# A change to a kernel

A Trainium2 kernel in raw Bass. Each change is traced through the code before it is run; then its result is given, and at the end why.

## The inputs

From the reference program:

~~~python
kernel_name = 'mk_adj_preln_d1_adj_r2_d83e45'
_drawn_inputs = setup_inputs
def setup_inputs(seed: int=0):
    np.random.seed(seed)
    _w = jnp.asarray
    def _rec_inputs():
        import jax
        import jax.numpy as jnp
        _gk = jax.random.key(seed)
        x = -0.0005207 + 1.001 * jax.random.normal(jax.random.fold_in(_gk, 1), (16, 512, 128), jnp.float32)
        _a = jax.random.bernoulli(jax.random.fold_in(_gk, 2), 0.015625, (16, 512, 512))
        _a = jnp.logical_or(_a, jnp.swapaxes(_a, -1, -2))
        _a = jnp.logical_or(_a, jnp.eye(512, dtype=bool))
        _af = _a.astype(jnp.float32)
        _af = _af * jax.random.uniform(jax.random.fold_in(_gk, 3), (16, 512, 512), jnp.float32, 0.05, 1)
        adj = _af
        return (x, adj)
    x, adj = _rec_inputs()
    def _L0_gnn_setup():
        import jax, jax.numpy as jnp
        import numpy as np
        B, N, F = (8, 512, 128)
        OUT, REL = (128, 16)
        NADJ = 7
        key = jax.random.key(seed)
        k0, k1, k2, k3, k4 = jax.random.split(key, 5)
        features = jax.random.normal(k0, (B, N, F), dtype=jnp.float32)
        A1 = jax.random.uniform(k1, (B, N, N), dtype=jnp.float32)
        A2 = jax.random.uniform(k2, (B, N, N), dtype=jnp.float32)
        W = jax.random.normal(k3, (NADJ, F + REL, OUT), dtype=jnp.float32) * 0.05
        W_edges = jnp.ones((NADJ, REL), dtype=jnp.float32)
        b = jax.random.uniform(k4, (N, OUT), dtype=jnp.float32, minval=-0.05, maxval=0.05)
        return {'features': features, 'A1': A1, 'A2': A2, 'W': W, 'W_edges': W_edges, 'b': b}
    _L0_gnn_all = _L0_gnn_setup()
    _L0_gnn_in = {k: v for k, v in _L0_gnn_all.items() if k in ('W', 'W_edges', 'b')}
    del _L0_gnn_all
    return {'x': x, 'adj': adj, 'L0_gnn_W': _L0_gnn_in['W'], 'L0_gnn_W_edges': _L0_gnn_in['W_edges'], 'L0_gnn_b': _L0_gnn_in['b']}
def setup_inputs(seed=0):
    import zlib
    import numpy as np
    out = dict(_drawn_inputs(seed))
    spreads = {'L0_gnn_W_edges': (1.0, 0.2)}
    factors = {'L0_gnn_b': 7.198}
    for name, (base, spread) in spreads.items():
        noise = np.random.default_rng([zlib.crc32(name.encode()), seed]).standard_normal(out[name].shape)
        drawn = base * np.exp(spread * noise) if base else spread * noise
        out[name] = jnp.asarray(drawn.astype(out[name].dtype))
    for name, factor in factors.items():
        out[name] = (out[name] * factor).astype(out[name].dtype)
    return out
~~~

## The kernel

This version passes the check below. Parts that the changes do not touch are left out, as marked.

~~~python
from contextlib import ExitStack
import concourse.bass as bass
from concourse import mybir
ALU = mybir.AluOpType
ACT = mybir.ActivationFunctionType
AXIS = mybir.AxisListType
F32 = mybir.dt.float32
F32R = mybir.dt.float32r
EPS = 1e-5
P = 128
H_RELS = (2, 5, 6)
AT_RELS = (3, 4)
A_RELS = (0, 1)
ORDER = H_RELS + AT_RELS + A_RELS
NPROD = len(ORDER)
ORDER_A = A_RELS + AT_RELS
NBEST = NPROD - 1
NH = len(H_RELS)
WHOLE = (0,)
SPLIT = (1, 2, 3)
NS = len(SPLIT)
ND = NS - 1
GROUP = 32
WARM_UP = 9
FIRST = 2
NX = 4
def gnn_kernel(nc: bass.Bass, x: bass.AP, xT: bass.AP, adj: bass.AP, adjT: bass.AP, W: bass.AP,
               W_rel: bass.AP, W_edges: bass.AP, biasT: bass.AP, outT: bass.AP):
    B, N, F = x.shape
    R, FE, O = W.shape
    REL = FE - F
    C = N // P
    assert F == P and O == P and N == C * P and N <= 512 and C * GROUP == P and R == NPROD and B % 2 == 0 and B >= 4
    HALF = C // 2
    HALVES = (slice(0, N // 2), slice(N // 2, N))
    x_dram = x.rearrange("b (c p) f -> b p c f", p=P)
    adj_dram = adj.rearrange("b (c p) m -> b p c m", p=P)
    adjT_dram = adjT.rearrange("b (c p) n -> b p c n", p=P)
    w_dram = W[:, :F, :].rearrange("r f o -> f r o")
    with ExitStack() as ctx:
        def sb(name, shape, dt=F32):
            return ctx.enter_context(nc.sbuf_tensor(name, shape, dt))
        def pair(name, shape, dt=F32):
            return [sb(f"{name}{i}", shape, dt) for i in range(2)]
        def bank(name):
            return ctx.enter_context(nc.psum_tensor(name, [P, 512], F32))
        def sem(name):
            return ctx.enter_context(nc.semaphore(name))
        x_sb = [sb(f"x_sb{i}", [P, C, F]) for i in range(NX)]
        adj_sb = pair("adj_sb", [P, C, N])
        adjT_sb = pair("adjT_sb", [P, C, N])
# ... lines 52 to 61 left out
        gT_hi = sb("gT_hi", [P, N], F32R)
        gT_lo = sb("gT_lo", [P, N], F32R)
        g_hi = sb("g_hi", [P, N], F32R)
        g_lo = sb("g_lo", [P, N], F32R)
        sums = pair("sums", [P, 2, C])
        sum_parts = pair("sum_parts", [P, C, 2, 2, GROUP], F32R)
        sumsT = sb("sumsT", [P, N], F32R)
        x_bias = pair("x_bias", [P, N])
        best = pair("best", [P, N])
        o_sb = pair("o_sb", [P, N])
        stats = sb("stats", [P, C, 6])
        mean_var = pair("mean_var", [P, C, 2])
        std = pair("std", [P, C])
# ... lines 75 to 95 left out
        c_rows = sb("c_rows", [P, O], F32R)
# ... lines 97 to 100 left out
        bank_s = bank_p[2]
        bank_c = bank_p[5]
        bank_of = bank_p + [bank_g]
# ... lines 104 to 107 left out
        adj_in = [sem(f"adj_in{i}") for i in range(2)]
        adjT_in = [sem(f"adjT_in{i}") for i in range(2)]
# ... lines 110 to 148 left out
        alo_ready = sem("alo_ready")
        alo_last_ready = sem("alo_last_ready")
        aThi_ready = sem("aThi_ready")
        aTlo_ready = sem("aTlo_ready")
        aTlo_last_ready = sem("aTlo_last_ready")
        sums_ready = sem("sums_ready")
        parts_hi = sem("parts_hi")
        parts_lo = sem("parts_lo")
        sumsT_psum = sem("sumsT_psum")
        sumsT_ready = sem("sumsT_ready")
        hT_psum = sem("hT_psum")
        hThi_ready = sem("hThi_ready")
        hTlo_ready = sem("hTlo_ready")
        gT_psum = sem("gT_psum")
        gThi_ready = sem("gThi_ready")
        gTlo_ready = sem("gTlo_ready")
        g_psum = sem("g_psum")
        ghi_ready = sem("ghi_ready")
        glo_ready = sem("glo_ready")
        prod_psum = sem("prod_psum")
# ... lines 169 to 174 left out
        def times(b):
            return 16 * ((b + 1) // 2)
        def x_loads(b):
            return 16 * (b // NX + int(b % NX > 0))
        def turns(b):
            return 16 * (b // 2 + 1)
        block = ctx.enter_context(nc.Block())
        @block.sync
        def _(sp):
            def load_x(b):
                q = b % NX
                if b >= NX:
                    sp.wait_ge(h_ready, b - NX + 1)
                    sp.wait_ge(h0_scaled, 1)
                sp.dma_start(x_sb[q][:, :, :], x_dram[b]).then_inc(x_in[q], 16)
            def load_adj(b):
                q = b % 2
                if b >= 2:
                    sp.wait_ge(sums_ready, 2 * (b - 2) + 1)
                    sp.wait_ge(gT_psum, b - 1)
                if b >= 2 + FIRST:
                    sp.wait_ge(alo_ready, (b - 1 - FIRST) * ND)
                    sp.wait_ge(alo_last_ready, b - 1 - FIRST)
                sp.dma_start(adj_sb[q][:, :, :], adj_dram[b]).then_inc(adj_in[q], 16)
            def load_adjT(b):
                q = b % 2
                if b >= 2:
                    sp.wait_ge(sums_ready, 2 * (b - 2) + 2)
                    sp.wait_ge(g_psum, b - 1)
                if b >= 2 + FIRST:
                    sp.wait_ge(aTlo_ready, (b - 1 - FIRST) * ND)
                    sp.wait_ge(aTlo_last_ready, b - 1 - FIRST)
                sp.dma_start(adjT_sb[q][:, :, :], adjT_dram[b]).then_inc(adjT_in[q], 16)
            def load_bias(b):
                q = b % 2
                if b >= 2:
                    sp.wait_ge(out_ready, b - 1)
                sp.dma_start(x_bias[q][:, :], biasT).then_inc(bias_in[q], 16)
            def store(b):
                sp.wait_ge(out_ready, b + 1)
                sp.dma_start(outT[b], o_sb[b % 2][:, :]).then_inc(stored[b % 2], 16)
            sp.dma_start(x_sb[0][:, :HALF, :], x_dram[0][:, :HALF, :]).then_inc(x0_in[0], 16)
            for c in range(C):
                sp.dma_start(adj_sb[0][:, c, :], adj_dram[0][:, c, :]).then_inc(adj0_in[c], 16)
            sp.dma_start(w_edge[:, :], W_edges).then_inc(wrel_in, 16)
            sp.dma_start(w_rel[:, :], W_rel).then_inc(wrel_in, 16)
            for c in range(C):
                sp.dma_start(adjT_sb[0][:, c, :], adjT_dram[0][:, c, :]).then_inc(adjT0_in[c], 16)
                if c == 0:
                    sp.dma_start(w_sb[:, 0:1, :], w_dram[:, 2:3, :]).then_inc(wh_in, 16)
                    sp.dma_start(w_sb[:, 1:3, :], w_dram[:, 5:7, :]).then_inc(wh_in, 16)
                    load_x(1)
            sp.dma_start(w_sb[:, 3:5, :], w_dram[:, 3:5, :]).then_inc(wa_in, 16)
            sp.dma_start(w_sb[:, 5:7, :], w_dram[:, 0:2, :]).then_inc(wa_in, 16)
            load_adj(1)
            load_adjT(1)
            load_x(2)
            load_bias(0)
            load_x(3)
            load_adj(2)
            load_adjT(2)
            load_bias(1)
            for b in range(1, B):
                if b + 3 < B:
                    load_x(b + 3)
                if b + 2 < B:
                    load_adj(b + 2)
                store(b - 1)
                if b + 1 < B:
                    load_bias(b + 1)
                if b + 2 < B:
                    load_adjT(b + 2)
            for i, nodes in enumerate(HALVES):
                sp.wait_ge(last_out_ready, i + 1)
                sp.dma_start(outT[B - 1][:, nodes], o_sb[(B - 1) % 2][:, nodes]).then_inc(last_stored, 16)
            sp.wait_ge(stored[0], turns(B - 2))
            sp.wait_ge(stored[1], turns(B - 3))
            sp.wait_ge(last_stored, 32)
        @block.gpsimd
        def _(pool):
            def part_sums(b):
                q = b % 2
                s = sums[q][:, :, :].rearrange("p d c -> p c d").unsqueeze(3).to_broadcast([P, C, 2, 2])
                pool.wait_ge(sums_ready, 2 * b + 2)
                if b >= 2:
                    pool.wait_ge(sumsT_psum, b - 1)
                for copy in range(2):
                    last = nc.gpsimd.tensor_copy(sum_parts[q][:, :, :, :, 2 * copy], s)
                last.then_inc(parts_hi, 1)
                pool.wait_ge(parts_hi, b + 1)
                for copy in range(2):
                    last = nc.gpsimd.tensor_tensor(sum_parts[q][:, :, :, :, 2 * copy + 1], s,
                                                   sum_parts[q][:, :, :, :, 2 * copy].bitcast(F32), ALU.subtract)
                last.then_inc(parts_lo, 1)
            def add_bias(b):
                q = b % 2
                pool.wait_ge(bias_in[q], turns(b))
                pool.dma_start(x_bias[q][:, :], xT[b], accum_op=ALU.add).then_inc(xb_in[q], 16)
            def finish(b):
                q = b % 2
                pool.wait_ge(xb_in[q], turns(b))
                if b >= 2:
                    pool.wait_ge(stored[q], turns(b - 2))
                pool.wait_ge(best_done, (b + 1) * NBEST)
                nc.gpsimd.tensor_tensor(o_sb[q][:, :], best[q][:, :], x_bias[q][:, :], ALU.add).then_inc(out_ready, 1)
            def split_adj_last(b):
                q = b % 2
                pool.wait_ge(ahi_ready, (b - FIRST + 1) * NS)
                nc.gpsimd.tensor_tensor(a_lo[q][:, ND, :], adj_sb[q][:, C - 1, :], a_hi[q][:, ND, :].bitcast(F32),
                                        ALU.subtract).then_inc(alo_last_ready, 1)
            def split_adjT_last(b):
                q = b % 2
                pool.wait_ge(aThi_ready, (b - FIRST + 1) * NS)
                nc.gpsimd.tensor_tensor(aT_lo[q][:, ND, :], adjT_sb[q][:, C - 1, :], aT_hi[q][:, ND, :].bitcast(F32),
                                        ALU.subtract).then_inc(aTlo_last_ready, 1)
# ... lines 290 to 296 left out
            nc.gpsimd.affine_select(out=blocks[:, :], in_=blocks[:, :], compare_op=ALU.is_ge, fill=0.0,
                                    base=0, pattern=[[-REL, R]], channel_multiplier=1).then_inc(blocks_begun, 1)
            pool.wait_ge(blocks_begun, 2)
            nc.gpsimd.affine_select(out=blocks[:, :], in_=blocks[:, :], compare_op=ALU.is_ge, fill=0.0,
                                    base=REL - 1, pattern=[[REL, R]], channel_multiplier=-1).then_inc(blocks_ready, 1)
            for q in range(2):
                last = nc.gpsimd.memset(sum_parts[q][:, :, :, :, :].bitcast(F32), 0.0)
            last.then_inc(parts_zeroed, 1)
            pool.wait_ge(whi_ready, 1)
            nc.gpsimd.tensor_tensor(w_lo[:, :NH, :], w_sb[:, :NH, :], w_hi[:, :NH, :].bitcast(F32),
                                    ALU.subtract).then_inc(wlo_ready, 1)
            pool.wait_ge(whi_ready, 2)
            nc.gpsimd.tensor_tensor(w_lo[:, NH:NH + 2, :], w_sb[:, NH:NH + 2, :], w_hi[:, NH:NH + 2, :].bitcast(F32),
                                    ALU.subtract).then_inc(wlo_ready, 1)
            pool.wait_ge(parts_zeroed, 1)
            part_sums(0)
            nc.gpsimd.tensor_tensor(w_lo[:, NH + 2:, :], w_sb[:, NH + 2:, :], w_hi[:, NH + 2:, :].bitcast(F32),
                                    ALU.subtract).then_inc(wlo_ready, 1)
            add_bias(0)
            part_sums(1)
            finish(0)
            add_bias(1)
            for b in range(1, B):
                if b >= 2:
                    finish(b - 1)
                if b + 1 < B:
                    pool.wait_ge(hlo_ready, b - FIRST + 2)
                    split_adj_last(b + 1)
                    add_bias(b + 1)
                    split_adjT_last(b + 1)
                    part_sums(b + 1)
        @block.scalar
        def _(act):
            def std_of(b):
                act.wait_ge(aggr_done, b + 1)
                if b >= 2:
                    act.wait_ge(rstd_ready, b - 1)
                nc.scalar.activation(std[b % 2][:, :], mean_var[b % 2][:, :, 1], ACT.Sqrt,
                                     bias=eps[:, :]).then_inc(std_ready, 1)
            def sum_adj(b):
                q = b % 2
                act.wait_ge(adj_in[q], times(b))
                for c in range(C):
                    last = nc.scalar.activation(summed[q][:, 0, c, :], adj_sb[q][:, c, :], ACT.Copy,
                                                accum_out=sums[q][:, 0, c:c + 1])
                last.then_inc(sums_ready, 1)
            def sum_adjT(b):
                q = b % 2
                act.wait_ge(adjT_in[q], times(b))
                for c in range(C):
                    last = nc.scalar.activation(summed[q][:, 1, c, :], adjT_sb[q][:, c, :], ACT.Copy,
                                                accum_out=sums[q][:, 1, c:c + 1])
                last.then_inc(sums_ready, 1)
            def split_adj(b):
                q = b % 2
                act.wait_ge(adj_in[q], times(b))
                if b >= 2 + FIRST:
                    act.wait_ge(gT_psum, b - 1)
                act.wait_ge(parts_lo, b - 1)
                for i, c in enumerate(SPLIT):
                    nc.scalar.activation(a_hi[q][:, i, :], adj_sb[q][:, c, :], ACT.Copy,
                                         accum_out=sums[q][:, 0, c:c + 1]).then_inc(ahi_ready, 1)
                for c in WHOLE:
                    last = nc.scalar.activation(summed[q][:, 0, c, :], adj_sb[q][:, c, :], ACT.Copy,
                                                accum_out=sums[q][:, 0, c:c + 1])
                last.then_inc(sums_ready, 1)
            def split_adjT(b):
                q = b % 2
                act.wait_ge(adjT_in[q], times(b))
                if b >= 2 + FIRST:
                    act.wait_ge(g_psum, b - 1)
                for i, c in enumerate(SPLIT):
                    nc.scalar.activation(aT_hi[q][:, i, :], adjT_sb[q][:, c, :], ACT.Copy,
                                         accum_out=sums[q][:, 1, c:c + 1]).then_inc(aThi_ready, 1)
                for c in WHOLE:
                    last = nc.scalar.activation(summed[q][:, 1, c, :], adjT_sb[q][:, c, :], ACT.Copy,
                                                accum_out=sums[q][:, 1, c:c + 1])
                last.then_inc(sums_ready, 1)
            def make_h(b):
                q = b % 2
                act.wait_ge(shift_ready, b + 1)
                if b >= 2:
                    act.wait_ge(g_psum, b - 1)
                    act.wait_ge(hT_psum, b - 1)
                if b >= 2 + FIRST:
                    act.wait_ge(hlo_ready, b - 1 - FIRST)
                for c in range(C):
                    last = nc.scalar.activation(h[q][:, c, :], x_sb[b % NX][:, c, :], ACT.Relu,
                                                bias=shift[q][:, c:c + 1], scale=rstd[q][:, c:c + 1])
                last.then_inc(h_ready, 1)
                if b < FIRST:
                    return
                act.wait_ge(h_ready, b + 1)
                nc.scalar.activation(h_hi[q][:, :, :], h[q][:, SPLIT[0]:, :], ACT.Copy).then_inc(hhi_ready, 1)
            def split_hT(b):
                act.wait_ge(hT_psum, b + 1)
                if b >= 1:
                    act.wait_ge(prod_psum, (b - 1) * NPROD + NH)
                nc.scalar.activation(hT_hi[:, :], bank_h[:, 0:N], ACT.Copy).then_inc(hThi_ready, 1)
            def split_gT(b):
                act.wait_ge(gT_psum, b + 1)
                if b >= 1:
                    act.wait_ge(prod_psum, b * NPROD - len(A_RELS))
                nc.scalar.activation(gT_hi[:, :], bank_gT[:, 0:N], ACT.Copy).then_inc(gThi_ready, 1)
            def split_g(b):
                act.wait_ge(g_psum, b + 1)
                if b >= 1:
                    act.wait_ge(prod_psum, b * NPROD)
                nc.scalar.activation(g_hi[:, :], bank_g[:, 0:N], ACT.Copy).then_inc(ghi_ready, 1)
            def copy_sumsT(b):
                act.wait_ge(sumsT_psum, b + 1)
                if b >= 1:
                    act.wait_ge(prod_psum, b * NPROD)
                nc.scalar.activation(sumsT[:, :], bank_s[:, 0:N], ACT.Copy).then_inc(sumsT_ready, 1)
            def begin_best(b):
                q = b % 2
                act.wait_ge(prod_psum, b * NPROD + 1)
                if b >= 2:
                    act.wait_ge(out_ready, b - 1)
                nc.scalar.activation(best[q][:, :], bank_of[0][:, 0:N], ACT.Identity,
                                     bias=c_col[:, ORDER[0]:ORDER[0] + 1]).then_inc(best_begun, 1)
            act.dma_start(x_sb[0][:, HALF:, :], x_dram[0][:, HALF:, :]).then_inc(x0_in[1], 16)
            act.wait_ge(ident_ready, 1)
            nc.scalar.activation(table_load[:, :], ident[:, 0:1], ACT.Sqrt)
            act.wait_ge(eps_ready, 1)
            act.wait_ge(half_aggr_done, 1)
            nc.scalar.activation(std[0][:, 0:HALF], mean_var[0][:, 0:HALF, 1], ACT.Sqrt,
                                 bias=eps[:, :]).then_inc(half_std_ready, 1)
# ... lines 425 to 436 left out
            for c in range(C):
                act.wait_ge(adj0_in[c], 16)
                last = nc.scalar.activation(summed[0][:, 0, c, :], adj_sb[0][:, c, :], ACT.Copy,
                                            accum_out=sums[0][:, 0, c:c + 1])
            last.then_inc(sums_ready, 1)
            split_gT(0)
            split_hT(0)
            for c in range(C):
                act.wait_ge(adjT0_in[c], 16)
                last = nc.scalar.activation(summed[0][:, 1, c, :], adjT_sb[0][:, c, :], ACT.Copy,
                                            accum_out=sums[0][:, 1, c:c + 1])
            last.then_inc(sums_ready, 1)
            std_of(1)
            split_g(0)
# ... lines 451 to 457 left out
            for b in range(1, B):
                if 2 <= b < B - 1:
                    split_adj(b + 1)
                if 2 <= b < B - 2:
                    std_of(b + 2)
                split_gT(b)
                split_hT(b)
                if b + 1 < B:
                    make_h(b + 1)
                split_g(b)
                copy_sumsT(b)
                begin_best(b)
                if b == 1:
                    split_adj(b + 1)
                    std_of(b + 2)
                if b + 1 < B:
                    split_adjT(b + 1)
        @block.vector
        def _(dve):
            def variance(b):
                q = b % 2
                for c in range(C):
                    if c == 0:
                        dve.wait_ge(x_in[b % NX], x_loads(b))
                    last = nc.vector.bn_stats(stats[:, c, :], x_sb[b % NX][:, c, :])
                last.then_inc(stats_done, 1)
                dve.wait_ge(stats_done, b + 1)
                if b >= 2:
                    dve.wait_ge(std_ready, b - 1)
                nc.vector.memset(wait_carrier[:, :], 0.0)
                for c in range(C):
                    last = nc.vector.bn_aggr(mean_var[q][:, c, :], stats[:, c, :])
                last.then_inc(aggr_done, 1)
            def first_variance(i, stats_sem, aggr_sem):
                dve.wait_ge(x0_in[i], 16)
                for c in range(i * HALF, (i + 1) * HALF):
                    last = nc.vector.bn_stats(stats[:, c, :], x_sb[0][:, c, :])
                last.then_inc(stats_sem, 1)
                dve.wait_ge(stats_sem, 1)
                nc.vector.memset(wait_carrier[:, :], 0.0)
                for c in range(i * HALF, (i + 1) * HALF):
                    last = nc.vector.bn_aggr(mean_var[0][:, c, :], stats[:, c, :])
                last.then_inc(aggr_sem, 1)
            def first_scale_and_shift(i, std_sem, rstd_sem, shift_sem):
                half = slice(i * HALF, (i + 1) * HALF)
                dve.wait_ge(std_sem, 1)
                nc.vector.reciprocal(rstd[0][:, half], std[0][:, half]).then_inc(rstd_sem, 1)
                dve.wait_ge(rstd_sem, 1)
                nc.vector.scalar_tensor_tensor(out=shift[0][:, half], in0=mean_var[0][:, half, 0], scalar=-1.0,
                                               in1=rstd[0][:, half], op0=ALU.mult, op1=ALU.mult).then_inc(shift_sem, 1)
            def scale_and_shift(b):
                q = b % 2
                dve.wait_ge(std_ready, b + 1)
                if b >= 2:
                    dve.wait_ge(h_ready, b - 1)
                if b == 2:
                    dve.wait_ge(h0_ready, 1)
                nc.vector.reciprocal(rstd[q][:, :], std[q][:, :]).then_inc(rstd_ready, 1)
                dve.wait_ge(rstd_ready, b + 1)
                nc.vector.scalar_tensor_tensor(out=shift[q][:, :], in0=mean_var[q][:, :, 0], scalar=-1.0,
                                               in1=rstd[q][:, :], op0=ALU.mult, op1=ALU.mult).then_inc(shift_ready, 1)
            def split_adj_lo(b):
                q = b % 2
                for i, c in enumerate(SPLIT[:ND]):
                    dve.wait_ge(ahi_ready, (b - FIRST) * NS + i + 1)
                    nc.vector.tensor_tensor(a_lo[q][:, i, :], adj_sb[q][:, c, :], a_hi[q][:, i, :].bitcast(F32),
                                            ALU.subtract).then_inc(alo_ready, 1)
            def split_adjT_lo(b):
                q = b % 2
                for i, c in enumerate(SPLIT[:ND]):
                    dve.wait_ge(aThi_ready, (b - FIRST) * NS + i + 1)
                    nc.vector.tensor_tensor(aT_lo[q][:, i, :], adjT_sb[q][:, c, :], aT_hi[q][:, i, :].bitcast(F32),
                                            ALU.subtract).then_inc(aTlo_ready, 1)
            def split_h_lo(b):
                q = b % 2
                dve.wait_ge(hhi_ready, b - FIRST + 1)
                nc.vector.tensor_tensor(h_lo[q][:, :, :], h[q][:, SPLIT[0]:, :], h_hi[q][:, :, :].bitcast(F32),
                                        ALU.subtract).then_inc(hlo_ready, 1)
            def split_hT_lo(b):
                dve.wait_ge(hThi_ready, b + 1)
                nc.vector.tensor_tensor(hT_lo[:, :], bank_h[:, 0:N], hT_hi[:, :].bitcast(F32),
                                        ALU.subtract).then_inc(hTlo_ready, 1)
            def split_gT_lo(b):
                dve.wait_ge(gThi_ready, b + 1)
                nc.vector.tensor_tensor(gT_lo[:, :], bank_gT[:, 0:N], gT_hi[:, :].bitcast(F32),
                                        ALU.subtract).then_inc(gTlo_ready, 1)
            def split_g_lo(b):
                dve.wait_ge(ghi_ready, b + 1)
                nc.vector.tensor_tensor(g_lo[:, :], bank_g[:, 0:N], g_hi[:, :].bitcast(F32),
                                        ALU.subtract).then_inc(glo_ready, 1)
            def take_best(b, i):
                q = b % 2
                r = ORDER[i]
                if i == 1:
                    dve.wait_ge(best_begun, b + 1)
                else:
                    dve.wait_ge(best_done, b * NBEST + i - 1)
                dve.wait_ge(prod_psum, b * NPROD + i + 1)
                product = bank_of[i][:, 0:N]
                if r in H_RELS:
                    op = nc.vector.scalar_tensor_tensor(out=best[q][:, :], in0=product, scalar=c_col[:, r:r + 1],
                                                        in1=best[q][:, :], op0=ALU.add, op1=ALU.max)
                else:
                    op = nc.vector.tensor_tensor(best[q][:, :], product, best[q][:, :], ALU.max)
                op.then_inc(best_done, 1)
# ... lines 563 to 596 left out
            nc.vector.tensor_tensor(c_rest[:, :], bank_c[:, P:2 * P], c_hi[:, :].bitcast(F32),
                                    ALU.subtract).then_inc(c_step, 1)
            dve.wait_ge(masks_ready, 1)
            dve.wait_ge(c_step, 2)
# ... lines 601 to 614 left out
            split_g_lo(1)
            variance(3)
            take_best(1, 1)
            take_best(1, 2)
            split_adj_lo(2)
            scale_and_shift(3)
            for i in range(NH, NPROD):
                take_best(1, i)
            for b in range(2, B):
                if b + 2 < B:
                    variance(b + 2)
                split_adjT_lo(b)
                split_gT_lo(b)
                split_hT_lo(b)
                if b + 2 < B:
                    scale_and_shift(b + 2)
                if b + 1 < B:
                    split_adj_lo(b + 1)
                    split_h_lo(b + 1)
                split_g_lo(b)
                for i in range(1, NPROD - int(b == B - 1)):
                    take_best(b, i)
            b, q = B - 1, (B - 1) % 2
            dve.wait_ge(xb_in[q], turns(B - 1))
            dve.wait_ge(stored[q], turns(b - 2))
            dve.wait_ge(best_done, B * NBEST - 1)
            for i, nodes in enumerate(HALVES):
                dve.wait_ge(prod_psum, B * NPROD + i)
                nc.vector.tensor_tensor(best[q][:, nodes], last_banks[i][:, nodes], best[q][:, nodes],
                                        ALU.max).then_inc(best_done, 1)
# ... lines 645 to 648 left out
        def _(pe):
            def turn_h(b):
                pe.wait_ge(h_ready, b + 1)
                if b >= 1:
                    pe.wait_ge(best_done, (b - 1) * NBEST + 1)
                for c in range(C):
                    last = nc.tensor.transpose(bank_h[:, c * P:(c + 1) * P], h[b % 2][:, c, :], ident[:, :])
                last.then_inc(hT_psum, 1)
            def turn_sums(b):
                pe.wait_ge(parts_lo, b + 1)
                if b >= 1:
                    pe.wait_ge(best_done, (b - 1) * NBEST + 2)
                for c in range(C):
                    last = nc.tensor.matmul(bank_s[:, c * P:(c + 1) * P],
                                            sum_parts[b % 2][:, c, :, :, :].rearrange("p d g k -> p (d g k)"),
                                            ident_r[:, :], start=True, stop=True)
                last.then_inc(sumsT_psum, 1)
            def aggregate_T_first():
                for c in range(C):
                    pe.wait_ge(adj0_in[c], 16)
                    if c < HALF:
                        pe.wait_ge(half_h_ready, c + 1)
                    elif c < C - 1:
                        pe.wait_ge(h_ready, 1)
                    else:
                        pe.wait_ge(h0_ready, 1)
                    last = nc.tensor.matmul(bank_gT[:, 0:N], h[0][:, c, :], adj_sb[0][:, c, :],
                                            start=(c == 0), stop=(c == C - 1))
                last.then_inc(gT_psum, 1)
            def aggregate_first():
                for c in range(C):
                    pe.wait_ge(adjT0_in[c], 16)
                    last = nc.tensor.matmul(bank_g[:, 0:N], h[0][:, c, :], adjT_sb[0][:, c, :],
                                            start=(c == 0), stop=(c == C - 1))
                last.then_inc(g_psum, 1)
            def aggregate_T_whole(b):
                q = b % 2
                pe.wait_ge(h_ready, b + 1)
                pe.wait_ge(adj_in[q], times(b))
                pe.wait_ge(gTlo_ready, b)
                for c in range(C):
                    last = nc.tensor.matmul(bank_gT[:, 0:N], h[q][:, c, :], adj_sb[q][:, c, :],
                                            start=(c == 0), stop=(c == C - 1))
                last.then_inc(gT_psum, 1)
            def aggregate_whole(b):
                q = b % 2
                pe.wait_ge(adjT_in[q], times(b))
                pe.wait_ge(best_done, b * NBEST)
                for c in range(C):
                    last = nc.tensor.matmul(bank_g[:, 0:N], h[q][:, c, :], adjT_sb[q][:, c, :],
                                            start=(c == 0), stop=(c == C - 1))
                last.then_inc(g_psum, 1)
            def aggregate_T(b):
# ... lines 702 to 713 left out
                for i in range(NS):
                    if i < ND:
                        pe.wait_ge(alo_ready, (b - FIRST) * ND + i + 1)
                    else:
                        pe.wait_ge(alo_last_ready, b - FIRST + 1)
                    last = nc.tensor.matmul(bank_gT[:, 0:N], h_hi[q][:, i, :], a_lo[q][:, i, :],
                                            start=False, stop=(i == NS - 1))
                last.then_inc(gT_psum, 1)
            def aggregate(b):
                q = b % 2
                pe.wait_ge(adjT_in[q], times(b))
                pe.wait_ge(best_done, b * NBEST)
                for c in WHOLE:
                    nc.tensor.matmul(bank_g[:, 0:N], h[q][:, c, :], adjT_sb[q][:, c, :],
                                     start=(c == WHOLE[0]), stop=False)
                for i in range(NS):
                    pe.wait_ge(aThi_ready, (b - FIRST) * NS + i + 1)
                    nc.tensor.matmul(bank_g[:, 0:N], h_hi[q][:, i, :], aT_hi[q][:, i, :], start=False, stop=False)
                    nc.tensor.matmul(bank_g[:, 0:N], h_lo[q][:, i, :], aT_hi[q][:, i, :], start=False, stop=False)
                for i in range(NS):
                    if i < ND:
                        pe.wait_ge(aTlo_ready, (b - FIRST) * ND + i + 1)
                    else:
                        pe.wait_ge(aTlo_last_ready, b - FIRST + 1)
                    last = nc.tensor.matmul(bank_g[:, 0:N], h_hi[q][:, i, :], aT_lo[q][:, i, :],
                                            start=False, stop=(i == NS - 1))
                last.then_inc(g_psum, 1)
            def begin_products(b):
                pe.wait_ge(sumsT_ready, b + 1)
                pe.wait_ge(crow_ready, 1)
                pe.wait_ge(glo_ready, b + 1)
                for i in range(NH, NPROD - int(b == B - 1)):
                    add_sums(i, bank_of[i], start=True)
                if b == B - 1:
                    pe.wait_ge(best_begun, B)
                    for nodes, to in zip(HALVES, last_banks):
                        add_sums(NPROD - 1, to, nodes, start=True)
            def add_sums(i, to, nodes=slice(0, N), start=False, stop=False):
                group = ORDER_A.index(ORDER[i])
                rows = slice(group * GROUP, (group + 1) * GROUP)
                return nc.tensor.matmul(to[:, nodes], c_rows[rows, :], sumsT[rows, nodes], start=start, stop=stop)
            def passes(i, dst, nodes=slice(0, N), start=False, stop=False):
                r = ORDER[i]
                if r in H_RELS:
                    hi, lo = hT_hi, hT_lo
                elif r in AT_RELS:
                    hi, lo = gT_hi, gT_lo
                else:
                    hi, lo = g_hi, g_lo
                nc.tensor.matmul(dst, w_hi[:, i, :], hi[:, nodes], start=start, stop=False)
                nc.tensor.matmul(dst, w_lo[:, i, :], hi[:, nodes], start=False, stop=False)
                return nc.tensor.matmul(dst, w_hi[:, i, :], lo[:, nodes], start=False, stop=stop)
            def product(b, i, nodes=slice(0, N), to=None):
                if i == 0:
                    if b >= 1:
                        pe.wait_ge(best_done, b * NBEST)
                    pe.wait_ge(hTlo_ready, b + 1)
                    pe.wait_ge(wlo_ready, 1)
                if i == 2:
                    pe.wait_ge(sumsT_ready, b + 1)
                if i == 3:
                    pe.wait_ge(gTlo_ready, b + 1)
                passes(i, (to or bank_of[i])[:, nodes], nodes, start=ORDER[i] in H_RELS,
                       stop=True).then_inc(prod_psum, 1)
            def products_first():
                product(0, 0)
                product(0, 1)
                pe.wait_ge(gTlo_ready, 1)
                pe.wait_ge(wlo_ready, 2)
                passes(3, bank_of[3][:, 0:N], start=True)
                passes(4, bank_of[4][:, 0:N], start=True)
                turn_sums(0)
                pe.wait_ge(crow_ready, 1)
                pe.wait_ge(wlo_ready, 3)
                pe.wait_ge(glo_ready, 1)
                passes(5, bank_of[5][:, 0:N], start=True)
                product(0, 2)
                passes(6, bank_of[6][:, 0:N], start=True)
                for i in range(NH, NPROD):
                    add_sums(i, bank_of[i], stop=True).then_inc(prod_psum, 1)
            pe.wait_ge(ident_ready, 1)
            for _ in range(WARM_UP):
                nc.tensor.matmul(bank_p[0][:, 0:P], ident[:, :], ident[:, :], start=True, stop=True)
            aggregate_T_first()
            turn_h(0)
            pe.wait_ge(e_ready, 1)
            nc.tensor.matmul(bank_c[:, 0:R], w_rel[:, :], e_blocks[:, :], start=True, stop=True)
            nc.tensor.matmul(bank_c[:, P:2 * P], e_rows[:, :, :].rearrange("k g s -> k (g s)"), w_rel[:, :],
                             start=True, stop=True).then_inc(c_psum, 1)
            aggregate_first()
            pe.wait_ge(identr_ready, 1)
            products_first()
            for b in range(1, B):
# ... lines 807 to 809 left out
                    aggregate_T(b)
                turn_h(b)
                if b < FIRST:
                    aggregate_whole(b)
                else:
                    aggregate(b)
                turn_sums(b)
                for i in range(NH):
                    product(b, i)
                begin_products(b)
                for i in range(NH, NPROD - int(b == B - 1)):
                    product(b, i)
            for nodes, to in zip(HALVES, last_banks):
                product(B - 1, NPROD - 1, nodes, to)
def kernel(x, adj, L0_gnn_W, L0_gnn_W_edges, L0_gnn_b):
    import numpy as np
    import concourse.bacc as bacc
    from concourse.bass_utils import run_bass_kernel_spmd
    batch, nodes, features = x.shape
# ... lines 829 to 838 left out
    nc = bacc.Bacc("TRN2", target_bir_lowering=False, num_devices=1)
    arrays, args = {}, []
    for name, a in given.items():
        arrays[f"in_{name}_dram"] = a
        args.append(nc.dram_tensor(f"in_{name}_dram", a.shape, mybir.dt.from_np(a.dtype), kind="ExternalInput").ap())
    args.append(nc.dram_tensor("out_0_dram", (batch, features, nodes), F32, kind="ExternalOutput").ap())
    gnn_kernel(nc, *args)
    r = run_bass_kernel_spmd(nc, [arrays], core_ids=[0])
    return np.ascontiguousarray(np.transpose(r.results[0]["out_0_dram"], (0, 2, 1)))
~~~

## The check

Each version is built for the chip and then run in the instruction-level simulator with its race detector on. The run must end, and the outputs must be finite and agree with the reference within bounds. A version can fail by a data race, a semaphore race, a deadlock, NaN or inf, wrong values, a read of memory that it has not written, or a refusal by the build. The simulator fills memory that was never written with NaN and refuses most reads of bytes that still belong to an earlier tile.

## Change 1, to the kernel above

~~~diff
--- before.py
+++ after.py
@@ -23,9 +23,10 @@
 GROUP = 32
 WARM_UP = 9
 FIRST = 2
+TURNED = 2
 NX = 4
 def gnn_kernel(nc: bass.Bass, x: bass.AP, xT: bass.AP, adj: bass.AP, adjT: bass.AP, W: bass.AP,
-               W_rel: bass.AP, W_edges: bass.AP, biasT: bass.AP, outT: bass.AP):
+               W_rel: bass.AP, W_edges: bass.AP, biasT: bass.AP, outT: bass.AP, scratch: bass.AP):
     B, N, F = x.shape
     R, FE, O = W.shape
     REL = FE - F
@@ -37,6 +38,7 @@
     adj_dram = adj.rearrange("b (c p) m -> b p c m", p=P)
     adjT_dram = adjT.rearrange("b (c p) n -> b p c n", p=P)
     w_dram = W[:, :F, :].rearrange("r f o -> f r o")
+    scratch_rows = scratch.rearrange("(j d r c) s -> d r c j s", d=2, r=4, c=C)
     with ExitStack() as ctx:
         def sb(name, shape, dt=F32):
             return ctx.enter_context(nc.sbuf_tensor(name, shape, dt))
@@ -65,7 +67,9 @@
         g_lo = sb("g_lo", [P, N], F32R)
         sums = pair("sums", [P, 2, C])
         sum_parts = pair("sum_parts", [P, C, 2, 2, GROUP], F32R)
-        sumsT = sb("sumsT", [P, N], F32R)
+        sumsT = pair("sumsT", [P, N], F32R)
+        sum_cols = sb("sum_cols", [P, 2, 2, 2, C], F32R)
+        sum_blocks = sb("sum_blocks", [P, GROUP])
         x_bias = pair("x_bias", [P, N])
         best = pair("best", [P, N])
         o_sb = pair("o_sb", [P, N])
@@ -156,6 +160,11 @@
         parts_lo = sem("parts_lo")
         sumsT_psum = sem("sumsT_psum")
         sumsT_ready = sem("sumsT_ready")
+        cols_hi = sem("cols_hi")
+        cols_lo = sem("cols_lo")
+        blocks_turned = sem("blocks_turned")
+        scratch_in = sem("scratch_in")
+        sumsT_in = [sem(f"sumsT_in{i}") for i in range(2)]
         hT_psum = sem("hT_psum")
         hThi_ready = sem("hThi_ready")
         hTlo_ready = sem("hTlo_ready")
@@ -187,24 +196,16 @@
                     sp.wait_ge(h_ready, b - NX + 1)
                     sp.wait_ge(h0_scaled, 1)
                 sp.dma_start(x_sb[q][:, :, :], x_dram[b]).then_inc(x_in[q], 16)
-            def load_adj(b):
-                q = b % 2
-                if b >= 2:
-                    sp.wait_ge(sums_ready, 2 * (b - 2) + 1)
-                    sp.wait_ge(gT_psum, b - 1)
-                if b >= 2 + FIRST:
-                    sp.wait_ge(alo_ready, (b - 1 - FIRST) * ND)
-                    sp.wait_ge(alo_last_ready, b - 1 - FIRST)
-                sp.dma_start(adj_sb[q][:, :, :], adj_dram[b]).then_inc(adj_in[q], 16)
-            def load_adjT(b):
-                q = b % 2
-                if b >= 2:
-                    sp.wait_ge(sums_ready, 2 * (b - 2) + 2)
-                    sp.wait_ge(g_psum, b - 1)
-                if b >= 2 + FIRST:
-                    sp.wait_ge(aTlo_ready, (b - 1 - FIRST) * ND)
-                    sp.wait_ge(aTlo_last_ready, b - 1 - FIRST)
-                sp.dma_start(adjT_sb[q][:, :, :], adjT_dram[b]).then_inc(adjT_in[q], 16)
+            def turn_sums(b):
+                i = b - TURNED + 1
+                q = b % 2
+                sp.wait_ge(blocks_turned, i)
+                sp.dma_start(scratch, sum_blocks[:, :]).then_inc(scratch_in, 16)
+                sp.wait_ge(scratch_in, 16 * i)
+                sp.wait_ge(prod_psum, (b - 1) * NPROD)
+                for g in range(len(ORDER_A)):
+                    sp.dma_start(sumsT[q][g * GROUP:g * GROUP + 4, :].rearrange("r (c j s) -> r c j s", c=C, s=GROUP)
+                                 .bitcast(F32), scratch_rows[g // 2]).then_inc(sumsT_in[q], 16)
             def load_bias(b):
                 q = b % 2
                 if b >= 2:
@@ -226,24 +227,26 @@
                     load_x(1)
             sp.dma_start(w_sb[:, 3:5, :], w_dram[:, 3:5, :]).then_inc(wa_in, 16)
             sp.dma_start(w_sb[:, 5:7, :], w_dram[:, 0:2, :]).then_inc(wa_in, 16)
-            load_adj(1)
-            load_adjT(1)
+            sp.dma_start(adj_sb[1][:, :, :], adj_dram[1]).then_inc(adj_in[1], 16)
+            sp.dma_start(adjT_sb[1][:, :, :], adjT_dram[1]).then_inc(adjT_in[1], 16)
             load_x(2)
             load_bias(0)
             load_x(3)
-            load_adj(2)
-            load_adjT(2)
+            sp.wait_ge(sums_ready, 1)
+            sp.wait_ge(gT_psum, 1)
+            sp.dma_start(adj_sb[0][:, :, :], adj_dram[2]).then_inc(adj_in[0], 16)
+            sp.wait_ge(sums_ready, 2)
+            sp.wait_ge(g_psum, 1)
+            sp.dma_start(adjT_sb[0][:, :, :], adjT_dram[2]).then_inc(adjT_in[0], 16)
             load_bias(1)
             for b in range(1, B):
+                if b >= TURNED:
+                    turn_sums(b)
                 if b + 3 < B:
                     load_x(b + 3)
-                if b + 2 < B:
-                    load_adj(b + 2)
                 store(b - 1)
                 if b + 1 < B:
                     load_bias(b + 1)
-                if b + 2 < B:
-                    load_adjT(b + 2)
             for i, nodes in enumerate(HALVES):
                 sp.wait_ge(last_out_ready, i + 1)
                 sp.dma_start(outT[B - 1][:, nodes], o_sb[(B - 1) % 2][:, nodes]).then_inc(last_stored, 16)
@@ -256,8 +259,6 @@
                 q = b % 2
                 s = sums[q][:, :, :].rearrange("p d c -> p c d").unsqueeze(3).to_broadcast([P, C, 2, 2])
                 pool.wait_ge(sums_ready, 2 * b + 2)
-                if b >= 2:
-                    pool.wait_ge(sumsT_psum, b - 1)
                 for copy in range(2):
                     last = nc.gpsimd.tensor_copy(sum_parts[q][:, :, :, :, 2 * copy], s)
                 last.then_inc(parts_hi, 1)
@@ -324,7 +325,6 @@
                     split_adj_last(b + 1)
                     add_bias(b + 1)
                     split_adjT_last(b + 1)
-                    part_sums(b + 1)
         @block.scalar
         def _(act):
             def std_of(b):
@@ -352,7 +352,10 @@
                 act.wait_ge(adj_in[q], times(b))
                 if b >= 2 + FIRST:
                     act.wait_ge(gT_psum, b - 1)
-                act.wait_ge(parts_lo, b - 1)
+                if b < 2 + TURNED:
+                    act.wait_ge(parts_lo, b - 1)
+                else:
+                    act.wait_ge(cols_lo, b - 1 - TURNED)
                 for i, c in enumerate(SPLIT):
                     nc.scalar.activation(a_hi[q][:, i, :], adj_sb[q][:, c, :], ACT.Copy,
                                          accum_out=sums[q][:, 0, c:c + 1]).then_inc(ahi_ready, 1)
@@ -405,9 +408,7 @@
                 nc.scalar.activation(g_hi[:, :], bank_g[:, 0:N], ACT.Copy).then_inc(ghi_ready, 1)
             def copy_sumsT(b):
                 act.wait_ge(sumsT_psum, b + 1)
-                if b >= 1:
-                    act.wait_ge(prod_psum, b * NPROD)
-                nc.scalar.activation(sumsT[:, :], bank_s[:, 0:N], ACT.Copy).then_inc(sumsT_ready, 1)
+                nc.scalar.activation(sumsT[b % 2][:, :], bank_s[:, 0:N], ACT.Copy).then_inc(sumsT_ready, 1)
             def begin_best(b):
                 q = b % 2
                 act.wait_ge(prod_psum, b * NPROD + 1)
@@ -415,6 +416,22 @@
                     act.wait_ge(out_ready, b - 1)
                 nc.scalar.activation(best[q][:, :], bank_of[0][:, 0:N], ACT.Identity,
                                      bias=c_col[:, ORDER[0]:ORDER[0] + 1]).then_inc(best_begun, 1)
+            def load_adj(b):
+                q = b % 2
+                act.wait_ge(sums_ready, 2 * (b - 2) + 1)
+                act.wait_ge(gT_psum, b - 1)
+                if b >= 2 + FIRST:
+                    act.wait_ge(alo_ready, (b - 1 - FIRST) * ND)
+                    act.wait_ge(alo_last_ready, b - 1 - FIRST)
+                act.dma_start(adj_sb[q][:, :, :], adj_dram[b]).then_inc(adj_in[q], 16)
+            def load_adjT(b):
+                q = b % 2
+                act.wait_ge(sums_ready, 2 * (b - 2) + 2)
+                act.wait_ge(g_psum, b - 1)
+                if b >= 2 + FIRST:
+                    act.wait_ge(aTlo_ready, (b - 1 - FIRST) * ND)
+                    act.wait_ge(aTlo_last_ready, b - 1 - FIRST)
+                act.dma_start(adjT_sb[q][:, :, :], adjT_dram[b]).then_inc(adjT_in[q], 16)
             act.dma_start(x_sb[0][:, HALF:, :], x_dram[0][:, HALF:, :]).then_inc(x0_in[1], 16)
             act.wait_ge(ident_ready, 1)
             nc.scalar.activation(table_load[:, :], ident[:, 0:1], ACT.Sqrt)
@@ -462,11 +479,16 @@
                     std_of(b + 2)
                 split_gT(b)
                 split_hT(b)
+                if b + 2 < B:
+                    load_adj(b + 2)
                 if b + 1 < B:
                     make_h(b + 1)
                 split_g(b)
-                copy_sumsT(b)
+                if b < TURNED:
+                    copy_sumsT(b)
                 begin_best(b)
+                if b + 2 < B:
+                    load_adjT(b + 2)
                 if b == 1:
                     split_adj(b + 1)
                     std_of(b + 2)
@@ -545,6 +567,20 @@
                 dve.wait_ge(ghi_ready, b + 1)
                 nc.vector.tensor_tensor(g_lo[:, :], bank_g[:, 0:N], g_hi[:, :].bitcast(F32),
                                         ALU.subtract).then_inc(glo_ready, 1)
+            def turn_blocks(b):
+                q = b % 2
+                i = b - TURNED + 1
+                s = sums[q][:, :, :].unsqueeze(2).to_broadcast([P, 2, 2, C])
+                dve.wait_ge(sums_ready, 2 * b + 2)
+                nc.vector.tensor_copy(sum_cols[:, :, :, 0, :], s).then_inc(cols_hi, 1)
+                dve.wait_ge(cols_hi, i)
+                nc.vector.tensor_tensor(sum_cols[:, :, :, 1, :], s, sum_cols[:, :, :, 0, :].bitcast(F32),
+                                        ALU.subtract).then_inc(cols_lo, 1)
+                dve.wait_ge(cols_lo, i)
+                if i >= 2:
+                    dve.wait_ge(scratch_in, 16 * (i - 1))
+                nc.vector.transpose(sum_blocks[:, :], sum_cols[:, :, :, :, :].rearrange("p d k s c -> p (d k s c)")
+                                    .bitcast(F32)).then_inc(blocks_turned, 1)
             def take_best(b, i):
                 q = b % 2
                 r = ORDER[i]
@@ -618,8 +654,10 @@
             take_best(1, 2)
             split_adj_lo(2)
             scale_and_shift(3)
-            for i in range(NH, NPROD):
+            for i in range(NH, NPROD - 1):
                 take_best(1, i)
+            turn_blocks(2)
+            take_best(1, NPROD - 1)
             for b in range(2, B):
                 if b + 2 < B:
                     variance(b + 2)
@@ -632,8 +670,11 @@
                     split_adj_lo(b + 1)
                     split_h_lo(b + 1)
                 split_g_lo(b)
-                for i in range(1, NPROD - int(b == B - 1)):
+                for i in range(1, NPROD - 1):
                     take_best(b, i)
+                if b + 1 < B:
+                    turn_blocks(b + 1)
+                    take_best(b, NPROD - 1)
             b, q = B - 1, (B - 1) % 2
             dve.wait_ge(xb_in[q], turns(B - 1))
             dve.wait_ge(stored[q], turns(b - 2))
@@ -738,20 +779,25 @@
                     last = nc.tensor.matmul(bank_g[:, 0:N], h_hi[q][:, i, :], aT_lo[q][:, i, :],
                                             start=False, stop=(i == NS - 1))
                 last.then_inc(g_psum, 1)
-            def begin_products(b):
-                pe.wait_ge(sumsT_ready, b + 1)
+            def take_sums(b):
+                if b < TURNED:
+                    pe.wait_ge(sumsT_ready, b + 1)
+                else:
+                    pe.wait_ge(sumsT_in[b % 2], 64 * (b // 2))
                 pe.wait_ge(crow_ready, 1)
                 pe.wait_ge(glo_ready, b + 1)
-                for i in range(NH, NPROD - int(b == B - 1)):
-                    add_sums(i, bank_of[i], start=True)
+                for i in range(NH, NH + len(AT_RELS)):
+                    add_sums(b, i, bank_of[i], stop=True).then_inc(prod_psum, 1)
+                for i in range(NH + len(AT_RELS), NPROD - int(b == B - 1)):
+                    add_sums(b, i, bank_of[i], start=True)
                 if b == B - 1:
                     pe.wait_ge(best_begun, B)
                     for nodes, to in zip(HALVES, last_banks):
-                        add_sums(NPROD - 1, to, nodes, start=True)
-            def add_sums(i, to, nodes=slice(0, N), start=False, stop=False):
+                        add_sums(b, NPROD - 1, to, nodes, start=True)
+            def add_sums(b, i, to, nodes=slice(0, N), start=False, stop=False):
                 group = ORDER_A.index(ORDER[i])
                 rows = slice(group * GROUP, (group + 1) * GROUP)
-                return nc.tensor.matmul(to[:, nodes], c_rows[rows, :], sumsT[rows, nodes], start=start, stop=stop)
+                return nc.tensor.matmul(to[:, nodes], c_rows[rows, :], sumsT[b % 2][rows, nodes], start=start, stop=stop)
             def passes(i, dst, nodes=slice(0, N), start=False, stop=False):
                 r = ORDER[i]
                 if r in H_RELS:
@@ -769,10 +815,8 @@
                         pe.wait_ge(best_done, b * NBEST)
                     pe.wait_ge(hTlo_ready, b + 1)
                     pe.wait_ge(wlo_ready, 1)
-                if i == 2:
+                if i == 2 and b < TURNED:
                     pe.wait_ge(sumsT_ready, b + 1)
-                if i == 3:
-                    pe.wait_ge(gTlo_ready, b + 1)
                 passes(i, (to or bank_of[i])[:, nodes], nodes, start=ORDER[i] in H_RELS,
                        stop=True).then_inc(prod_psum, 1)
             def products_first():
@@ -790,7 +834,7 @@
                 product(0, 2)
                 passes(6, bank_of[6][:, 0:N], start=True)
                 for i in range(NH, NPROD):
-                    add_sums(i, bank_of[i], stop=True).then_inc(prod_psum, 1)
+                    add_sums(0, i, bank_of[i], stop=True).then_inc(prod_psum, 1)
             pe.wait_ge(ident_ready, 1)
             for _ in range(WARM_UP):
                 nc.tensor.matmul(bank_p[0][:, 0:P], ident[:, :], ident[:, :], start=True, stop=True)
@@ -813,11 +857,15 @@
                     aggregate_whole(b)
                 else:
                     aggregate(b)
-                turn_sums(b)
+                if b < TURNED:
+                    turn_sums(b)
                 for i in range(NH):
                     product(b, i)
-                begin_products(b)
-                for i in range(NH, NPROD - int(b == B - 1)):
+                pe.wait_ge(gTlo_ready, b + 1)
+                for i in range(NH, NH + len(AT_RELS)):
+                    passes(i, bank_of[i][:, 0:N], start=True)
+                take_sums(b)
+                for i in range(NH + len(AT_RELS), NPROD - int(b == B - 1)):
                     product(b, i)
             for nodes, to in zip(HALVES, last_banks):
                 product(B - 1, NPROD - 1, nodes, to)
@@ -842,6 +890,7 @@
         arrays[f"in_{name}_dram"] = a
         args.append(nc.dram_tensor(f"in_{name}_dram", a.shape, mybir.dt.from_np(a.dtype), kind="ExternalInput").ap())
     args.append(nc.dram_tensor("out_0_dram", (batch, features, nodes), F32, kind="ExternalOutput").ap())
+    args.append(nc.dram_tensor("scratch_dram", (P, GROUP), F32, kind="Internal").ap())
     gnn_kernel(nc, *args)
     r = run_bass_kernel_spmd(nc, [arrays], core_ids=[0])
     return np.ascontiguousarray(np.transpose(r.results[0]["out_0_dram"], (0, 2, 1)))
~~~

### Trace

1. The diff, in order.
- Constants and signature: `TURNED = 2`, a DRAM argument `scratch` of (128, 32), and the view `scratch_rows` in order d r c j s.
- Buffers: `sumsT` becomes a pair; `sum_cols` is [128,2,2,2,4] F32R, `sum_blocks` is [128,32] F32.
- Semaphores: `cols_hi`, `cols_lo`, `blocks_turned`, `scratch_in`, `sumsT_in[2]`.
- SP: loses `load_adj`/`load_adjT`, keeps batches 1 and 2 inline, gains `turn_sums`.
- Pool: `part_sums` only for 0 and 1, without its `sumsT_psum` wait.
- ACT: the `split_adj` wait switches to `cols_lo`, `copy_sumsT` loses its `prod_psum` wait, the adjacency loads join this queue.
- DVE: `turn_blocks` before the last `take_best`.
- PE: products 3 and 4 run passes first and sums last; `take_sums` replaces `begin_products`.
- Host: an Internal DRAM tensor, appended last.

2. Layout. A column of `sum_cols` is m = 16d+8k+4h+c. The Trainium skill's VectorE page says that DVE transposes 32x32 blocks independently, so `sum_blocks[32j+m, s]` = `sum_cols[32j+s, m]`. The scratch row is j·32+d·16+r·4+c with r = 2k+h, which matches "(j d r c) s". The destination column is c·128+j·32+s, and node c·128+p has p = 32j+s. It matches.

3. Rows. The old path put hi, lo, hi, lo at k = 0..3 of group 2d+g. The new path writes `g * GROUP:g * GROUP + 4` from `scratch_rows[g // 2]`, the same order. Who writes rows 4..31? `copy_sumsT(1)` writes all 128 rows of `sumsT[1]`. The call for batch 0 is in the unprinted startup lines, and `product(0, 2)` waits for its `sumsT_ready`. Those rows hold zeros from the memset of `sum_parts`, and the later DMAs leave them alone.

4. Operands. `s` has shape [P,2,2,4], as has `sum_cols[:, :, :, 0, :]`. The transpose is SBUF to SBUF, F32 to F32, on [128,32]. Each DMA destination takes its partitions from dim 0 (4 rows), and the source has shape [4,4,4,32]. Those are four dimensions as written, and c and j are swapped in DRAM. The Trainium skill does not say that a plain copy is refused for this, so some risk of a build refusal stays. The dtypes are equal after `.bitcast(F32)`, so there is no cast on HWDGE. The values were rounded when DVE wrote F32R.

5. Scratch write then read. SP issues the write, waits `scratch_in >= 16*i`, then issues four reads. The Trainium skill's DMA page says that the same queue does not order dependent DMAs and that the full completion count does; that wait is present.

6. Does the next write to scratch overtake the last reads? SP has no wait on `sumsT_in`. For batch 3, SP needs `blocks_turned >= 2`. DVE gets to `turn_blocks(3)` after `take_best(2, 5)`, which waits `prod_psum >= 20`. PE increments for batch 2 are 15, 16, 17 (products 0..2), 18, 19 (sums), 20 (product 5). Number 18 comes after `pe.wait_ge(sumsT_in[0], 64)`, which covers 4 x 16. The reads landed before the write is issued. At b=15 the same chain runs through `take_best(14, 5)`. Closed.

7. `sum_blocks` and `sum_cols` reuse. The transpose waits `scratch_in >= 16*(i-1)` before rewriting `sum_blocks`. The copy into `sum_cols` follows the chain of step 6, which started from the previous `blocks_turned`, so the earlier transpose had completed. Within one call, `cols_hi` and `cols_lo` are waited before the dependent reads.

8. `sums` reuse. `split_adj(4)` waits `cols_lo >= 1`, and batch 2 is i=1. `split_adj(3)` waits `parts_lo >= 2`, which is `part_sums(1)`. At b=15, `cols_lo >= 12` is batch 13. `split_adjT` follows `split_adj` of the same batch on ACT.

9. `sumsT` reuse. For b=2, SP waits `prod_psum >= 7`; for b=15, 98, which ends batch 13, the last reader of that slot. `copy_sumsT(0)` and `copy_sumsT(1)` are each the first write of their slot, so the lost wait had nothing to guard. Could two rounds on `sumsT_in[0]` mix? Batch 4's DMAs need `prod_psum >= 21`, beyond PE's wait for 64; the next target is 128. For odd b, 3 gives 64 and 15 gives 448 = 7 x 64. Closed.

10. Adjacency loads on ACT. `load_adj(4)` at loop 2 waits `sums_ready >= 5`, `gT_psum >= 3`, `alo_ready >= 2`, `alo_last_ready >= 1`: every reader of batch 2. `load_adjT(4)` waits `sums_ready >= 6`, `g_psum >= 3` and the aT counterparts. `adj_in[1]` is incremented by SP for batch 1, then by ACT for batch 3. `gT_psum >= 2` comes after PE's `aggregate_T_whole(1)` saw 16, so the increments do not overlap. The waits inlined on SP for batch 2 equal the old ones (1, 1 and 2, 1).

11. PE banks. Banks 3 and 4 get `start=True` on the first pass and then `add_sums(..., stop=True)` with `start=False`, one group per bank. Their old readers ended by `best_done >= b*NBEST` in `product(b, 0)`. `glo_ready` is still waited before `bank_g` receives sums. `gTlo_ready` is waited before passes 3 and 4. `split_gT(b)` needs `b*7-2`, the fifth increment, which follows both gT passes. Bank 2 no longer holds sums for b>=2, so dropping the `sumsT_ready` wait there exposes nothing. `last_banks` is not printed, but its writes now only come later than before, under the same `glo_ready` and `best_begun` waits.

12. Deadlock: DVE `turn_blocks(b+1)` stands before `take_best(b, 6)` and waits `sums_ready >= 2b+4`, given by ACT `split_adjT(b+1)` at the end of loop b. Does ACT need the last best of b first? In loop b it waits `prod_psum >= b*7+1`, `g_psum >= b+1`, and `shift_ready` for b+1, which DVE gave in loop b-1. None needs `take_best(b, 6)`. For b=1, `split_adjT(2)` needs SP's batch 2 load, which waits only on batch 0, and `std_of(3)` needs `variance(3)`, earlier on DVE.

13. SP progress. `turn_sums(b)` waits `blocks_turned` from DVE loop b-1 and comes after `store(b-2)`, `load_bias(b)`, which need `finish(b-2)`. `load_x(b+2)` is issued in loop b-1, in time for `variance(b+2)`. Pool's `add_bias(b)` needs SP loop b-1, whose waits go no further than batch b-2's output and products. PE `aggregate(b)` needs Pool's `split_adjT_last(b)` behind it; no cycle.

14. Last batch. DVE takes best 1..5 only, reaching 95, and waits `B*NBEST-1` = 95. `prod_psum` reaches 105+3+2+1 = 111, then 112 and 113 for the halves; the waits are 112 and 113.

15. `aggregate_T` and `kernel` are partly unprinted; nothing the diff adds rests on those lines, and the host order (out, scratch) matches the signature. SBUF grows by 2048+128+128 bytes, which is small.

16. Weighing. The riskiest new access is the rewrite of `scratch` while earlier reads may be in flight; `take_best(b, 5)` before `turn_blocks(b + 1)`, with PE's `sumsT_in` wait behind it, closes it. What remains is builder acceptance of the four-dimensional copies and of the fp32 transpose. No fault was found, so a pass is expected.

Verdict before the run: it passes the check (chance of passing: 80 in 100).

### Result

The version passed the check. It also gave the right result on a Trainium2 chip.

## Why change 1 passed

A near version failed with a data race:

~~~text
RaceCondition: Single-core race (core 0)
WRITE(adj_sb1) without proper synchronization with prior op READ(adj_sb1) which is Activation instruction #26, but this WRITE is only synchronized with Activation instructions through #25. The current op is SDMA packets on HWDGE queue of Activation (qActDynamicHW) engines 0,1,2,3,4,5,6,7,8,9,10,11,12,13,14,15 (#1 on engine 0).
Prior Instruction I-536 : ACT Activation wait:S[adj_in1]>=16 out=[dt.bfloat16@summed1_set:[[4096, 128], [1, 512]], dt.float32@sums1_set:[[8, 128], [1, 1]]] in=[dt.float32@adj_sb1_set:[[2048, 128], [1, 512]], 0, 1, 0] func=ActivationFunctionType.Copy 
[cut]
~~~

From that version to this one:

~~~diff
--- before.py
+++ after.py
@@ -419,4 +419,5 @@
             def load_adj(b):
                 q = b % 2
+                act.wait_ge(sums_ready, 2 * (b - 2) + 1)
                 act.wait_ge(gT_psum, b - 1)
                 if b >= 2 + FIRST:
@@ -426,4 +427,5 @@
             def load_adjT(b):
                 q = b % 2
+                act.wait_ge(sums_ready, 2 * (b - 2) + 2)
                 act.wait_ge(g_psum, b - 1)
                 if b >= 2 + FIRST:
~~~

The place most easily broken is the move of the adjacency loads onto the Activation queue. `sum_adj(1)` reads `adj_sb[1]` on ACT, and `load_adj(3)` then starts a DMA from ACT into the same buffer. `act.wait_ge(sums_ready, 2 * (b - 2) + 1)`, 3 for batch 3, holds the DMA until the last of those reads has raised `sums_ready`.

The near version lacks that line. `act.wait_ge(gT_psum, b - 1)` covers only PE's reads; ACT is synchronized with its own activations only through #25. The message names the DMA on `qActDynamicHW` writing `adj_sb1` against Activation #26, which reads `adj_sb1` into `summed1` and `sums1` after `adj_in1>=16`. That is likely a read of `sum_adj(1)`, and the write likely `load_adj(3)`. The second hunk restores the same guard, `2 * (b - 2) + 2`, for `adjT_sb`; its removal alone was not run.

The deciding rule, from the message: an earlier activation on the issuing engine does not by itself order that engine's DMA; a wait that covers its completion, or an explicit drain, must. A skill page agrees that the sequencer waits only for dispatch of earlier engine instructions, not completion. The kernel before the change had the same two waits on SP. `scratch` reuse is held by PE's `sumsT_in` wait, reached through `take_best(b, 5)`.

The trace in hindsight. The forecast was right. Step 10 decided it: it recounted `sums_ready >= 5` and 6 for batch 4 as covering the ACT readers, which is what the near version lacks. It did not say that being on the same queue does not replace the wait, and step 16 ranked `scratch` as riskier.
Step 13 is false in "whose waits go no further than batch b-2's output and products": SP loop b-1 also runs `turn_sums(b - 1)`, whose `blocks_turned` wait is for batch b-1's sums (b=3: `blocks_turned >= 1`, batch 2). DVE gives it in its batch b-2 part, so no cycle arises.
The result settles step 4's doubt about these copies and step 16's about the fp32 transpose. Steps 3, 11 and 15 touch left-out lines.

To carry over. When a DMA moves onto the queue of an engine that itself reads the destination buffer, check that a wait that covers that engine's own last read, directly or through another engine, or an explicit drain, stands before the DMA, besides the waits for other engines.
